# A change to a kernel

A Trainium2 kernel in raw Bass. Each change is traced through the code before it is run; then its result is given, and at the end why.

## The inputs

From the reference program:

~~~python
kernel_name = 'mk_vit_tower_d1_tok_img2048_r4_05d85d'
~~~

The reference program's inputs, by name, type and shape:

~~~text
x: float32 [32, 64, 64, 2]
L0_tok_A: float32 [64, 64, 64, 2]
L0_tok_B: float32 [64, 64, 2]
L0_tok_log_dt: float32 [64, 1]
L0_attn_wq: float32 [512, 512]
L0_attn_wk: float32 [512, 512]
L0_attn_wv: float32 [512, 512]
L0_attn_wo: float32 [512, 512]
L0_attn_fq1_w: float32 [32, 32]
L0_attn_fq1_b: float32 [32]
L0_attn_fq2_w: float32 [32, 32]
L0_attn_fq2_b: float32 [32]
L0_attn_fk1_w: float32 [32, 32]
L0_attn_fk1_b: float32 [32]
L0_attn_fk2_w: float32 [32, 32]
L0_attn_fk2_b: float32 [32]
L0_attn_norm_w: float32 [32]
L0_ffn_gate_w: float32 [512, 32]
L0_ffn_w_gate: float32 [32, 512, 192]
L0_ffn_w_up: float32 [32, 512, 192]
L0_ffn_w_down: float32 [32, 192, 512]
~~~

## The kernel

This version passes the check below. Parts that the changes do not touch are left out, as marked.

~~~python
import concourse.bass as bass
from concourse import mybir
from contextlib import ExitStack
def s4_attention_moe_tower(
    nc: bass.Bass,
    a_rows: bass.AP,
    a_cols: bass.AP,
    b_col: bass.AP,
    c_col: bass.AP,
    log_dt: bass.AP,
    wq_t: bass.AP,
    wk_t: bass.AP,
    wv_t: bass.AP,
    wo_t: bass.AP,
    feat_t: bass.AP,
    feat_b: bass.AP,
    norm_w: bass.AP,
    gate_w: bass.AP,
    w_in: bass.AP,
    w_down: bass.AP,
    out: bass.AP,
):
# ... lines 23 to 25 left out
    ALU = mybir.AluOpType
    ACT = mybir.ActivationFunctionType
    AX = mybir.AxisListType.X
    ds = bass.ds
    HEADS, NST, CH, L = 64, 64, 32, 512
    T, D = CH * HEADS, L
    KC = D // 128
    DK, NH = 32, 16
    CHUNK = HEADS
    HPC = 128 // DK
    E, TOPK = 32, 8
    CAP = 2 * (T * TOPK // E)
    SUBS, HPS = 4, 4
    HPI = SUBS * HPS
    K_TURNS = HEADS // HPI
    TPG = 2
    GT = TPG * 128
    GROUPS = T // GT
    INTER = 192
    GU = 2 * INTER
    WROW = KC * GU + D
    WSLOT = WROW + D
    WSLOTS = 4
    TPE = CAP // 128
    COLS = E * TPE
    NB = 8
    TILES = -(-(T * TOPK // 128 + E - 1) // NB) * NB
    XROW = D + E
    EPS = 1e-5
    SCALE = float(DK) ** -0.5
    ctx = ExitStack()
    with ctx:
        def sb(name, shape, dt=fp32):
            return ctx.enter_context(nc.sbuf_tensor(name, shape, dt))
        def sem(name):
            return ctx.enter_context(nc.semaphore(name))
        def sems(name, n):
            return [sem(f"{name}{i}") for i in range(n)]
        psum = [ctx.enter_context(nc.psum_tensor(f"bank{i}", [128, 512], fp32)) for i in range(8)]
        h0_dram = nc.dram_tensor("h0_dram", [CH, HEADS, KC, 128], fp32, kind="Internal").ap()
        h0_tok = h0_dram.rearrange("c h b l -> (c h) (b l)")
        x_dram = nc.dram_tensor("x_dram", [T + 128, XROW], fp32, kind="Internal").ap()
        slot_dram = nc.dram_tensor("slot_dram", [128 * COLS, 1], i32, kind="Internal").ap()
        hid = sb("hid", [128, T // 128, D])
        ident = sb("ident", [128, 128])
        tri = sb("tri", [128, 128])
        ones = sb("ones", [128, 128])
# ... lines 73 to 80 left out
        sgn = sb("sgn", [128, 1])
        ident_hi = sb("ident_hi", [128, HPS, NST])
        dtb = sb("dtb", [128, HEADS])
        hd = sb("hd", [128, HEADS])
# ... lines 85 to 111 left out
        until_i = sb("until_i", [1, E], i32)
        wts_sb = sb("wts_sb", [128, WSLOTS * WSLOT])
        idxc = [sb(f"idxc{i}", [128, 1], u32) for i in range(NB)]
        REGION = 26 * 1024
        region = sb("region", [128, REGION])
        used = [0]
        def carve(*shape):
            n = 1
            for s in shape:
                n *= s
            a = region[:, used[0]:used[0] + n]
            used[0] += n
            assert used[0] <= REGION, used[0]
            names = "abcd"[:len(shape)]
            if len(shape) == 1:
                return a
            spec = f"p ({' '.join(names)}) -> p {' '.join(names)}"
            return a.rearrange(spec, **{k: v for k, v in zip(names[1:], shape[1:])})
        RX = carve(HPI, 256)
        TY = carve(HPI, 256)
        st_rlo = carve(HPI, NST)
        st_rhi = carve(HPI, NST)
        st_tlo = carve(HPI, NST)
        st_thi = carve(HPI, NST)
        st_c = carve(HPI, CH)
        p2 = carve(HPI, NST)
        k_rows = carve(HPI, 128)
        used[0] = 0
        xn = carve(TPG, D)
        xT = carve(KC, GT)
        qb = carve(KC, GT)
        kb = carve(KC, GT)
        vb = carve(TPG, D)
        f1 = carve(2, GT)
        sT = carve(TPG, HPC, KC, CHUNK)
        sq = carve(2, TPG * KC * CHUNK)
        rt = carve(2, TPG * KC * CHUNK)
        ob = carve(2, TPG * KC * CHUNK)
        oT = carve(TPG, KC, 128)
        xn2 = carve(TPG, D)
        xT2 = carve(KC, GT)
        wqT = carve(KC, D)
        wkT = carve(KC, D)
        wvT = carve(KC, D)
        bst = carve(TPG, 6)
        mv = carve(TPG, 2)
        rstd = carve(TPG)
        rstd2 = carve(TPG)
        mx = carve(TPG)
        lg = carve(TPG, E)
        ex = carve(TPG, E)
        esum = carve(TPG)
        er = carve(TPG)
        pr = carve(TPG, E)
        top8 = carve(TPG, 8)
# ... lines 167 to 194 left out
        k_stR = sem("k_stR")
        k_mm = sems("k_mm", SUBS)
        k_r = sems("k_r", SUBS)
        k_t = sems("k_t", SUBS)
        k_ti = sems("k_ti", SUBS)
        k_own = sem("k_own")
        k_out = sem("k_out")
# ... lines 202 to 205 left out
        a_xn, a_xn2 = sem("a_xn"), sem("a_xn2")
        a_var, a_var2 = sem("a_var"), sem("a_var2")
        a_std, a_std2 = sem("a_std"), sem("a_std2")
        a_sq = sem("a_sq")
        a_on = sem("a_on")
# ... lines 211 to 219 left out
        a_idd = sem("a_idd")
        t_pe = sem("t_pe")
        t_dve = sem("t_dve")
        t_slots = sem("t_slots")
        f_win = sem("f_win")
        p_seen = sem("p_seen")
        pe_seen = sem("pe_seen")
        f_idx = sem("f_idx")
        f_xg = sems("f_xg", NB)
        f_xtf, f_xt = sem("f_xtf"), sem("f_xt")
        f_gu, f_sg, f_h = sem("f_gu"), sem("f_sg"), sem("f_h")
        f_htf, f_ht = sem("f_htf"), sem("f_ht")
        f_y, f_ye = sem("f_y"), sem("f_ye")
        f_done = sem("f_done")
        f_scat = sem("f_scat")
        SQ0, SQ1, SQ2, PL, KR0 = 0, 1, 2, 3, 4
        NKR = 7
        Y1 = KR0 + NKR
        FIN = Y1 + 3
        LEVELS = FIN + 1
        SQUARES = [lv for lv in range(Y1) if lv != PL]
        TURNED = range(Y1 - 1)
        k_order = []
        for n in range(LEVELS * SUBS):
            k_order.append(("mm", n // SUBS, n % SUBS))
            if n >= 2 and (n - 2) // SUBS in TURNED:
                k_order.append(("tr", (n - 2) // SUBS, (n - 2) % SUBS))
        def numbered(steps):
            return {step: n + 1 for n, step in enumerate(steps)}
        M_EV = numbered([(kind, lv) for kind, lv, u in k_order if u == 0])
        R_EV = [("x", -1)]
        for lv in range(Y1):
            R_EV += [("hi", lv), ("lo", lv)] if lv in SQUARES else [("lo", lv)]
            R_EV += [("x", lv)] if lv != SQ0 else []
        R_EV = numbered(R_EV + [("x", FIN)])
        T_EV = []
        for lv in range(Y1):
            T_EV += [("lo", lv)] if lv in SQUARES else []
            T_EV += [("t", lv)] if lv in TURNED else []
        T_EV = numbered(T_EV + [("y", Y1 + i) for i in range(3)])
        NM_EV, NR_EV, NT_EV = len(M_EV), len(R_EV), len(T_EV)
        C_W2 = 3 * HPC + 2
        T_DVE = 14
        def gathered(t, u):
            return 16 * (t // NB + 1) if isinstance(t, int) else (16 // NB) * (t - u) + 16
        def heads_of(u):
            return range(u * HPS, (u + 1) * HPS)
        def sub(u):
            return slice(u * HPS, (u + 1) * HPS)
        norm_o = ["N.0", "N.1"]
        products_o = [f"P.{j}" for j in range(TPG)]
        experts_in = [f"T2.{k}" for k in range(KC)] + ["LG"]
        def s_units(j):
            return [f"S.{j}.{i}" for i in range(HPC)]
        def attention_units(before):
            units = [f"T1.{k}" for k in range(KC)]
            units += norm_o if before else []
            units += ["Q.0", "Q.1", "Q.2"]
            units += products_o if before else []
            units += ["Q.3", "K.0", "K.1", "K.2"]
            units += experts_in if before else []
            units += ["K.3"]
            for m in range(KC):
                units += [f"FQ1.{m}", f"FQ2.{m}", f"FK1.{m}", f"FK2.{m}"]
            units += ["V.0"]
            units += ["POS"] if before else []
            units += ["V.1"] + s_units(0) + s_units(1) + ["O.0", "O.1"]
            return units
        class Part:
            def __init__(self, units, before, group):
                self.units, self.before, self.group = units, before, group
                self.at, self.uses = {}, [0] * 8
                for n, name in enumerate(units):
                    self.at[name] = (n % 8, self.uses[n % 8])
                    self.uses[n % 8] += 1
            def count(self, name, g):
                b, c = self.at[name]
                return b, (g - self.group) * self.uses[b] + self.before[b] + c
            def after(self, runs):
                return [x + runs * y for x, y in zip(self.before, self.uses)]
        a_first = Part(attention_units(False), [0] * 8, 0)
        a_group = Part(attention_units(True), a_first.after(1), 1)
        a_last = Part(norm_o + products_o + experts_in + ["POS"], a_group.after(GROUPS - 1), GROUPS)
        @block.sync
        def _(sp):
            sp.dma_start(dtb[:, :], log_dt[0, :].partition_broadcast(128)).then_inc(c_in, 16)
            sp.dma_start(bcol[:, :], b_col).then_inc(c_in, 16)
            def load_expert(e, slot):
                at = slot * WSLOT
                src = w_in[e] if isinstance(e, int) else w_in[ds(e, 1)].rearrange("a p n -> (a p) n")
                low = w_down[e] if isinstance(e, int) else w_down[ds(e, 1)].rearrange("a p n -> (a p) n")
                sp.dma_start(wts_sb[:, at:at + WROW], src).then_inc(f_win, 16)
                sp.dma_start(wts_sb[0:64, at + WROW:at + WSLOT], low).then_inc(f_win, 16)
            def load_turn(t):
                hs = ds(t * HPI, HPI) if not isinstance(t, int) else slice(t * HPI, (t + 1) * HPI)
                sp.dma_start(st_rlo, a_rows[:, hs, :]).then_inc(k_in, 16)
                sp.dma_start(st_rhi[0:64], a_rows[64:128, hs, :]).then_inc(k_in, 16)
                sp.dma_start(st_rhi[64:128], a_rows[0:64, hs, :]).then_inc(k_in, 16)
                sp.dma_start(st_tlo, a_cols[:, hs, :]).then_inc(k_in, 16)
                sp.dma_start(st_thi[0:64], a_cols[64:128, hs, :]).then_inc(k_in, 16)
                sp.dma_start(st_thi[64:128], a_cols[0:64, hs, :]).then_inc(k_in, 16)
                sp.dma_start(st_c, c_col[:, hs, :]).then_inc(k_in, 16)
            def store_turn(t):
                for u in range(SUBS):
                    sp.wait_ge(k_r[u], t * NR_EV + NR_EV)
                hs = ds(t * HPI, HPI) if not isinstance(t, int) else slice(t * HPI, (t + 1) * HPI)
                for b in range(KC):
                    sp.dma_start(h0_dram[:, hs, b, :], k_rows[32 * b:32 * b + 32]).then_inc(k_out, 16)
# ... lines 328 to 343 left out
            with sp.Fori(0, K_TURNS - 1) as it:
                nxt = sp.snap(it + 1)
                sp.wait_ge(k_ti[SUBS - 1], nxt)
                sp.wait_ge(k_stR, SUBS * it + SUBS)
                load_turn(nxt)
                store_turn(it)
# ... lines 350 to 381 left out
        def _(pool):
            own = [0]
            def link(ins):
                own[0] += 1
                ins.then_inc(c_poolx, 1)
                pool.wait_ge(c_poolx, own[0])
            link(pool.memset(ident[:, :], 0.0))
            link(pool.affine_select(out=ident[:, :], in_=ident[:, :], compare_op=ALU.not_equal, fill=1.0,
                                    base=0, pattern=[[-1, 128]], channel_multiplier=1))
            link(pool.memset(sgn[:, :], 1.0))
            link(pool.memset(sgn[0:64, :], -1.0))
            for q in range(HPS):
                last = pool.tensor_copy(ident_hi[:, q, :], ident[:, 64:128])
            last.then_inc(c_pool, 1)
            def first_t(it):
                pool.wait_ge(k_in, 112 * it + 112)
                for u in range(SUBS):
                    pool.wait_ge(k_mm[u], it * NM_EV + 1)
                    def dts(x, n):
                        return x[:, ds(it * HPI + u * HPS, HPS)].unsqueeze(2).to_broadcast([128, HPS, n])
                    pool.tensor_tensor(TY[:, sub(u), 0:64], st_tlo[:, sub(u), :], dts(hdn, NST), ALU.mult)
                    pool.tensor_tensor(TY[:, sub(u), 64:128], st_thi[:, sub(u), :], dts(hd, NST), ALU.mult)
                    pool.tensor_tensor(TY[:, sub(u), 128:160], st_c[:, sub(u), :], dts(hdn, CH), ALU.mult)\
                        .then_inc(k_ti[u], 1)
            pool.wait_ge(c_dve, 3)
            first_t(0)
            link(pool.memset(ones[:, :], 1.0))
            link(pool.affine_select(out=tri[:, :], in_=ones[:, :], compare_op=ALU.is_gt, fill=0.0,
                                    base=0, pattern=[[1, 128]], channel_multiplier=-1))
            link(pool.tensor_tensor(mask[0:64, :], tri[0:64, 0:64], ident[0:64, 0:64], ALU.add))
            link(pool.tensor_tensor(mask[64:128, :], tri[64:128, 64:128], ident[64:128, 64:128], ALU.add))
            link(pool.memset(head_mean[:, :], 0.0))
            for i in range(HPC):
# ... lines 415 to 423 left out
            link(pool.tensor_copy(ui[:, 0, :], mask[0:E, 0:E]))
            link(pool.tensor_copy(ui[:, 1, :], ident[0:E, 0:E]))
            link(pool.memset(blk[:, :, :], 0.0))
            pool.memset(epsc[:, :], EPS)
# ... lines 428 to 448 left out
            def gather(t, u):
                col = pool.value_load(step_i[1:2, ds(t, 1)], min_val=0, max_val=COLS)
                pool.tensor_copy(idxc[u][:, :], slots[:, ds(col, 1)].bitcast(u32)).then_inc(f_idx, 1)
                pool.wait_ge(f_idx, 1)
                pool.sem_inc(f_idx, -1)
                pool.indirect_dma_start(
                    out=xg[u], out_offset=None, in_=x_dram,
                    in_offset=bass.IndirectOffsetOnAxis(ap=idxc[u][:, 0:1], axis=0)).then_inc(f_xg[u], 16)
            def add_rows(t, u):
                pool.wait_ge(f_ye, t + 3)
                pool.sem_inc(p_seen, 1)
                pool.indirect_dma_start(
                    out=out, out_offset=bass.IndirectOffsetOnAxis(ap=idxc[u][:, 0:1], axis=0),
                    in_=ysb[u % 2], in_offset=None, compute_op=ALU.add).then_inc(f_scat, 16)
            def added(t):
                pool.wait_ge(f_scat, 16 * t + 16)
                pool.sem_inc(f_done, 1)
            for t in range(NB - 1):
                gather(t, t)
            def step(t, u):
                add_rows(t, u)
                if not isinstance(t, int) or t + NB - 1 < TILES:
                    gather(t + NB - 1, (u + NB - 1) % NB)
                added(t)
            with pool.Fori(0, TILES // NB - 1) as it:
                for u in range(NB):
                    step(NB * it + u, u)
            for t in range(TILES - NB, TILES):
                step(t, t % NB)
        @block.tensor
        def _(pe):
            for u in range(SUBS):
                pe.sem_inc(k_mm[u], 1)
            with pe.Fori(0, K_TURNS) as it:
                for kind, lv, u in k_order:
                    alpha = psum[2 * u][:, :].rearrange("p (q n) -> p q n", q=HPS)
                    beta = psum[2 * u + 1][:, :].rearrange("p (q n) -> p q n", q=HPS)
                    if kind == "tr":
                        pe.wait_ge(k_r[u], it * NR_EV + R_EV["lo", lv])
                        if lv in SQUARES:
                            pe.wait_ge(k_t[u], it * NT_EV + T_EV["lo", lv])
                        for q, h in enumerate(heads_of(u)):
                            last = pe.transpose(beta[:, q, :], RX[:, h, 0:128], ident[:, :])
                        last.then_inc(k_mm[u], 1)
                        continue
                    need_r = {SQ0: ("x", -1), SQ1: ("lo", SQ0)}.get(lv, ("x", min(lv - 1, Y1 - 1)))
                    pe.wait_ge(k_r[u], it * NR_EV + R_EV[need_r])
                    if lv == SQ0:
                        pe.wait_ge(k_ti[u], it + 1)
                    else:
                        need_t = ("t", lv - 1) if lv < Y1 else ("lo", lv - 1) if lv == Y1 else ("y", lv - 1)
                        pe.wait_ge(k_t[u], it * NT_EV + T_EV[need_t])
                    for q, h in enumerate(heads_of(u)):
                        Rm, Tm = RX[:, h, 0:128], TY[:, h, 0:128]
                        if lv == SQ0:
                            last = pe.matmul(alpha[:, q, 0:64], Tm, RX[:, h, 64:128], start=True, stop=True)
                        elif lv in (SQ1, SQ2):
                            last = pe.matmul(alpha[:, q, :], Tm, RX[:, h, 64:192], start=True, stop=True)
                        elif lv == PL:
                            last = pe.matmul(alpha[:, q, 0:64], Tm, RX[:, h, 128:192], start=True, stop=True)
                        elif lv < Y1:
                            n = 1 << (lv - KR0)
                            last = pe.matmul(alpha[:, q, 0:64 + n], Tm, RX[:, h, 64:128 + n], start=True, stop=True)
                            if lv == KR0:
                                last = pe.matmul(alpha[:, q, 96:128], Rm, TY[:, h, 128:160], start=True, stop=True)
                        elif lv < FIN:
                            c = 128 + CH * (lv - Y1)
                            last = pe.matmul(beta[:, q, 0:CH], Rm, TY[:, h, c:c + CH], start=True, stop=True)
                        else:
                            last = pe.matmul(alpha[:, q, :], TY[:, h, 128:256], RX[:, h, 128:256],
                                             start=True, stop=True)
                    last.then_inc(k_mm[u], 1)
            pe.wait_ge(c_pool, 2)
            pe.wait_ge(c_w, 16 * 3)
            pe.wait_ge(c_w2, 16 * C_W2)
            pe.wait_ge(c_dve, 5)
            for b in range(8):
                pe.sem_inc(a_free[b], 1)
            def attention(part, g):
                def bank(name):
                    b, n = part.count(name, g)
                    pe.wait_ge(a_free[b], n + 1)
                    return psum[b]
                def filled(ins, name):
                    ins.then_inc(a_full[part.at[name][0]], 1)
                def taken(name):
                    b, n = part.count(name, g)
                    pe.wait_ge(a_free[b], n + 2)
                def all_taken(names):
                    for name in {part.at[name][0]: name for name in names}.values():
                        taken(name)
                for name in part.units:
                    kind, *ix = name.split(".")
                    ix = [int(x) for x in ix]
                    ps = bank(name)
                    if kind in ("T1", "T2"):
                        k = ix[0]
                        if kind == "T1":
                            pe.wait_ge(a_xn, g + 1)
                        else:
                            pe.wait_ge(a_xn2, g)
                        src = xn if kind == "T1" else xn2
                        for j in range(TPG):
                            last = pe.transpose(ps[:, j * 128:(j + 1) * 128], src[:, j, k * 128:(k + 1) * 128],
                                                ident[:, :])
                    elif kind in ("Q", "K"):
                        m = ix[0]
                        wt = wqT if kind == "Q" else wkT
                        for k in range(KC):
                            if kind == "Q" and m == 0:
                                taken(f"T1.{k}")
                            last = pe.matmul(ps[:, 0:GT], wt[:, k, m * 128:(m + 1) * 128], xT[:, k, :],
                                             start=(k == 0), stop=(k == KC - 1))
                    elif kind == "V":
                        j = ix[0]
                        for k in range(KC):
                            last = pe.matmul(ps[:, :], xT[:, k, j * 128:(j + 1) * 128], wvT[:, k, :],
                                             start=(k == 0), stop=(k == KC - 1))
                    elif kind in ("FQ1", "FQ2", "FK1", "FK2"):
                        m = ix[0]
                        src = qb if kind[1] == "Q" else kb
                        if kind[2] == "1":
                            taken(f"{kind[1]}.{m}")
                        f = (0 if kind[1] == "Q" else 2) + int(kind[2]) - 1
                        last = pe.matmul(ps[:, 0:GT], blk[:, f, :], src[:, m, :], start=True, stop=True)
                    elif kind == "S":
                        j, i = ix
                        r = slice(DK * i, DK * i + DK)
                        for m in range(KC):
                            if j == 0 and i == 0:
                                taken(f"FQ2.{m}")
                                taken(f"FK2.{m}")
                            for q in range(2):
                                c = slice(j * 128 + q * CHUNK, j * 128 + (q + 1) * CHUNK)
                                last = pe.matmul(ps[q * CHUNK:(q + 1) * CHUNK, m * CHUNK:(m + 1) * CHUNK],
                                                 kb[r, m, c], qb[r, m, c], start=True, stop=True,
                                                 tile_position=(DK * i, q * CHUNK))
                    elif kind == "O":
                        q = ix[0]
                        rows = slice(q * CHUNK, (q + 1) * CHUNK)
                        for j in range(TPG):
                            all_taken([f"V.{j}"] + s_units(j))
                            pe.sem_inc(pe_seen, 1)
                            for m in range(KC):
                                c = (j * KC + m) * CHUNK
                                for i in range(HPC):
                                    h = HPC * m + i
                                    last = pe.matmul(ps[DK * i:DK * (i + 1), c:c + CHUNK],
                                                     vb[rows, j, h * DK:(h + 1) * DK], sT[rows, j, i, m, :],
                                                     start=True, stop=True, tile_position=(q * CHUNK, DK * i))
                    elif kind == "N":
                        pe.wait_ge(a_sq, 2 * (g - 1) + ix[0] + 1)
                        last = pe.matmul(ps[:, :], head_mean[:, :], sq[:, ix[0], :], start=True, stop=True)
                    elif kind == "P":
                        j = ix[0]
                        pe.wait_ge(a_on, 2 * g)
                        for k in range(KC):
                            last = pe.matmul(ps[:, :], oT[:, j, k, :], woT[:, k, :],
                                             start=(k == 0), stop=(k == KC - 1))
                    elif kind == "LG":
                        for j in range(TPG):
                            for k in range(KC):
                                if j == 0:
                                    taken(f"T2.{k}")
                                last = pe.matmul(ps[:, j * E:(j + 1) * E], xT2[:, k, j * 128:(j + 1) * 128],
                                                 gwT[:, k, :], start=(k == 0), stop=(k == KC - 1))
                    elif kind == "POS":
                        pe.wait_ge(a_sel, g)
                        for j in range(TPG):
                            o = ps[:, j * E:(j + 1) * E]
                            pe.matmul(o, tri[:, :], sel[:, j, :], start=True, stop=False)
                            for jj in range(j):
                                pe.matmul(o, ones[:, :], sel[:, jj, :], start=False, stop=False)
                            last = pe.matmul(o, ones[:, :], carry[:, :], start=False, stop=True)
                    filled(last, name)
            attention(a_first, 0)
# ... lines 625 to 627 left out
            pe.wait_ge(t_dve, 1)
            pe.matmul(psum[0][0:E, 0:128], carry[:, :], ones[:, :], start=True, stop=True).then_inc(t_pe, 1)
            pe.wait_ge(t_dve, 3)
            pe.matmul(psum[1][:, 0:2 * E], ntc[:, :], ui[:, :, :].rearrange("p a b -> p (a b)"),
                      start=True, stop=True).then_inc(t_pe, 1)
            pe.wait_ge(t_dve, 10)
            pe.transpose(psum[2][0:2, 0:128], step_t[:, 0, :], ident[:, :])
            pe.transpose(psum[2][0:2, 128:256], step_t[:, 1, :], ident[:, :]).then_inc(t_pe, 1)
            for x in (f_xtf, f_gu, f_htf, f_y):
                pe.sem_inc(x, 2)
            pe.wait_ge(t_dve, T_DVE)
            def turn_inputs(t, u):
                pe.wait_ge(f_xg[u], gathered(t, u))
                pe.wait_ge(f_xt, t + 1)
                ps = psum[u % 2]
                for k in range(KC):
                    last = pe.transpose(ps[:, k * 128:(k + 1) * 128], xg[u][:, k * 128:(k + 1) * 128], ident[:, :])
                last.then_inc(f_xtf, 1)
            def expert_of(t):
                e = pe.value_load(step_i[0:1, ds(t, 1)], min_val=0, max_val=E - 1)
                return e, weights_of(t)
            def weights_of(t):
                return pe.value_load(woff_i[0:1, ds(t, 1)], min_val=0, max_val=(WSLOTS - 1) * WSLOT)
            def gate_up(t, u, e, at):
                pe.wait_ge(f_win, 32 * e + 32)
                pe.wait_ge(f_xt, t + 3)
                pe.wait_ge(f_h, t + 1)
                ps = psum[2 + u % 2]
                for k in range(KC):
                    last = pe.matmul(ps[:, 0:GU], xgT[u % 2][:, k, :], wts_sb[:, ds(at + k * GU, GU)],
                                     start=(k == 0), stop=(k == KC - 1))
                last.then_inc(f_gu, 1)
            def turn_products(t, u):
                pe.wait_ge(f_h, t + 3)
                pe.wait_ge(f_ht, t + 1)
                ps = psum[4 + u % 2]
                pe.transpose(ps[:, 0:128], hg[u % 2][:, 0:128], ident[:, :])
                pe.transpose(ps[0:64, 128:256], hg[u % 2][:, 128:192], ident[:, :]).then_inc(f_htf, 1)
            def down(t, u, at):
                pe.wait_ge(f_ht, t + 3)
                pe.wait_ge(f_ye, t + 1)
                ps = psum[6 + u % 2]
                pe.matmul(ps[:, :], hT[u % 2][:, 0, :], wts_sb[:, ds(at + KC * GU, D)], start=True, stop=False)
                pe.matmul(ps[:, :], hT[u % 2][0:64, 1, :], wts_sb[0:64, ds(at + WROW, D)], start=False, stop=True)\
                    .then_inc(f_y, 1)
            def step(t, u):
# ... lines 674 to 676 left out
                    offset[u] = at
                if not known or 0 <= t - 2:
                    at_down = offset.pop((u - 2) % NB, None)
                    if at_down is None:
                        at_down = weights_of(t - 2)
                    down(t - 2, (u - 2) % NB, at_down)
                if not known or t + 1 < TILES:
                    turn_inputs(t + 1, (u + 1) % NB)
                if not known or 0 <= t - 1 < TILES:
                    turn_products(t - 1, (u - 1) % NB)
                if not known or 0 <= t < TILES:
                    gate_up(t, u, e, at)
            offset = {}
            for t in range(-1, NB):
                step(t, t % NB)
            offset.clear()
            with pe.Fori(1, TILES // NB - 1) as it:
                for u in range(NB):
                    step(NB * it + u, u)
            offset.clear()
            for t in range(TILES - NB, TILES + 2):
                step(t, t % NB)
        @block.scalar
        def _(act):
            act.wait_ge(c_in, 32)
            act.activation(hd[:, :], dtb[:, :], ACT.Exp).then_inc(c_exp, 1)
            with act.Fori(0, K_TURNS) as it:
                for n in range(FIN * SUBS + 2):
                    lv, u = (n - 2) // SUBS, (n - 2) % SUBS
                    if n >= 2 and lv in TURNED:
                        beta = psum[2 * u + 1][:, :].rearrange("p (q n) -> p q n", q=HPS)
                        act.wait_ge(k_mm[u], it * NM_EV + M_EV["tr", lv] + 1)
                        act.activation(TY[:, sub(u), 0:128], beta[:, :, :], ACT.Copy).then_inc(k_t[u], 1)
                    lv, u = n // SUBS, n % SUBS
                    if lv in SQUARES:
                        act.wait_ge(k_r[u], it * NR_EV + R_EV["hi", lv])
                        act.activation(RX[0:64, sub(u), 0:64], RX[64:128, sub(u), 64:128], ACT.Copy)\
                            .then_inc(k_t[u], 1)
                    elif Y1 <= lv < FIN:
                        beta = psum[2 * u + 1][:, :].rearrange("p (q n) -> p q n", q=HPS)
                        c = 128 + CH * (lv - Y1 + 1)
                        act.wait_ge(k_mm[u], it * NM_EV + M_EV["mm", lv] + 1)
                        act.activation(TY[:, sub(u), c:c + CH], beta[:, :, 0:CH], ACT.Copy).then_inc(k_t[u], 1)
            def root(x, var, std, n):
                act.wait_ge(var, n)
                act.activation(x, x, ACT.Sqrt, bias=epsc[:, 0:1]).then_inc(std, 1)
            def attention(part, g, has_next):
                def full(name):
                    b, n = part.count(name, g)
                    act.wait_ge(a_full[b], n + 1)
                    return psum[b]
                def taken(name):
                    b, n = part.count(name, g)
                    act.wait_ge(a_free[b], n + 2)
                def free(ins, name):
                    ins.then_inc(a_free[part.at[name][0]], 1)
                for name in part.units:
                    kind, *ix = name.split(".")
                    ix = [int(x) for x in ix]
                    if kind in ("T1", "T2"):
                        if name == "T2.0":
                            root(rstd2, a_var2, a_std2, g)
                        if kind == "T1" or ix[0] % 2 == 0:
                            dst = xT if kind == "T1" else xT2
                            free(act.activation(dst[:, ix[0], :], full(name)[:, 0:GT], ACT.Copy), name)
                    elif kind in ("Q", "K", "V"):
                        dst = {"Q": qb, "K": kb, "V": vb}[kind]
                        n = D if kind == "V" else GT
                        free(act.activation(dst[:, ix[0], :], full(name)[:, 0:n], ACT.Copy), name)
                        if name == f"K.{KC - 1}" and has_next:
                            root(rstd, a_var, a_std, g + 2)
                    elif kind in ("FQ1", "FK1"):
                        m = ix[0]
                        if m >= 1:
                            taken(f"FQ2.{m - 1}" if kind == "FQ1" else f"FK2.{m - 1}")
                        if kind == "FQ1":
                            last = act.activation(f1[:, 0, :], full(name)[:, 0:GT], ACT.Identity, bias=fbs[:, 0:1],
                                                  scale=SCALE)
                        else:
                            last = act.activation(f1[:, 1, :], full(name)[:, 0:GT], ACT.Identity, bias=fb[:, 2:3])
                        free(last, name)
                    elif kind == "O":
                        q = ix[0]
                        act.activation(sq[:, q, :], full(name)[:, :], ACT.Square).then_inc(a_sq, 1)
                        free(act.activation(ob[:, q, :], psum[part.at[name][0]][:, :], ACT.Copy), name)
                    elif kind == "N":
                        free(act.activation(rt[:, ix[0], :], full(name)[:, :], ACT.Sqrt, bias=epsc[:, 0:1]), name)
                    elif kind == "LG":
                        taken(name)
                        act.activation(ex, lg, ACT.Exp).then_inc(a_ex, 1)
            root(rstd, a_var, a_std, 1)
            attention(a_first, 0, True)
            with act.Fori(1, GROUPS - 1) as g:
                attention(a_group, g, True)
            attention(a_group, GROUPS - 1, False)
            attention(a_last, GROUPS, False)
            act.sem_inc(f_xt, 2)
            act.sem_inc(f_sg, 2)
            def inputs_out(t, u):
                act.wait_ge(f_xtf, t + 3)
                act.wait_ge(f_gu, t + 1)
                act.activation(xgT[u % 2], psum[u % 2][:, :].rearrange("p (a b) -> p a b", a=KC), ACT.Copy)\
                    .then_inc(f_xt, 1)
            def silu(t, u):
                act.wait_ge(f_gu, t + 3)
                act.wait_ge(f_h, t + 1)
                act.activation(sg[u % 2], psum[2 + u % 2][:, 0:INTER], ACT.Silu).then_inc(f_sg, 1)
            inputs_out(0, 0)
            with act.Fori(0, TILES // NB - 1) as it:
# ... lines 786 to 793 left out
        def _(dve):
# ... lines 795 to 801 left out
            OWN_K = 2 * SUBS
            with dve.Fori(0, K_TURNS) as it:
                own = [0]
                def link(ins):
                    own[0] += 1
                    ins.then_inc(k_own, 1)
                    dve.wait_ge(k_own, it * OWN_K + own[0])
                dve.wait_ge(k_in, 112 * it + 112)
                for u in range(SUBS):
                    dve.wait_ge(k_mm[u], it * NM_EV + 1)
                    def dts(x, n):
                        return x[:, ds(it * HPI + u * HPS, HPS)].unsqueeze(2).to_broadcast([128, HPS, n])
                    dve.tensor_tensor(RX[:, sub(u), 64:128], st_rhi[:, sub(u), :], dts(hds, NST), ALU.mult)\
                        .then_inc(k_own, 1)
                    dve.tensor_tensor(RX[:, sub(u), 0:64], st_rlo[:, sub(u), :], dts(hd, NST), ALU.mult)\
                        .then_inc(k_stR, 1)
                    own[0] += 1
                    dve.wait_ge(k_own, it * OWN_K + own[0])
                    dve.tensor_tensor(RX[:, sub(u), 128:192], RX[:, sub(u), 64:128], ident_hi[:, :, :], ALU.add)\
                        .then_inc(k_r[u], 1)
                for lv in range(LEVELS):
                    if Y1 <= lv < FIN:
                        continue
                    for u in range(SUBS):
                        alpha = psum[2 * u][:, :].rearrange("p (q n) -> p q n", q=HPS)
                        S = sub(u)
                        dve.wait_ge(k_mm[u], it * NM_EV + M_EV["mm", lv] + 1)
                        if lv == PL:
                            dve.scalar_tensor_tensor(RX[:, S, 64:128], alpha[:, :, 0:64], 2.0, p2[:, S, :],
# ... lines 831 to 835 left out
                            last = dve.tensor_copy(RX[:, S, 128:129],
                                                   bcol[:, ds(it * HPI + u * HPS, HPS)].unsqueeze(2))
                        elif lv == FIN:
                            if u == 0:
                                dve.wait_ge(k_out, 16 * KC * it + 16)
                            last = dve.tensor_copy(k_rows[:, S, :], alpha[:, :, :])
                        else:
                            dve.tensor_copy(RX[:, S, 64:128], alpha[:, :, 0:64]).then_inc(k_r[u], 1)
                            dve.tensor_scalar(RX[64:128, S, 0:64], alpha[0:64, :, 0:64], -1.0, None, ALU.mult)\
                                .then_inc(k_r[u], 1)
                            if lv == SQ0:
                                continue
                            if lv < PL:
                                last = dve.tensor_tensor(RX[:, S, 128:192], alpha[:, :, 64:128], RX[:, S, 128:192],
                                                         ALU.add)
                                if lv == SQ2:
                                    link(last)
                                    last = dve.scalar_tensor_tensor(p2[:, S, :], RX[:, S, 128:192], 2.0,
                                                                    ident_hi[:, :, :], ALU.mult, ALU.subtract)
                            else:
                                n = 1 << (lv - KR0)
                                last = dve.tensor_copy(RX[:, S, 128 + n:128 + 2 * n], alpha[:, :, 64:64 + n])
                                if lv == KR0:
                                    last = dve.tensor_tensor(TY[:, S, 128:160], alpha[:, :, 96:128],
                                                             TY[:, S, 128:160], ALU.add)
                        last.then_inc(k_r[u], 1)
# ... lines 862 to 868 left out
            def bc(x, n):
                return x.unsqueeze(2).to_broadcast([128, x.shape[1], n])
            def tile_of(g, j):
                if isinstance(g, int):
                    return hid[:, g * TPG + j, :]
                return hid[:, ds(g * TPG + j, 1), :].rearrange("p a d -> p (a d)")
            def attention(part, g, has_next):
                own = [0]
                def link(ins):
                    own[0] += 1
                    ins.then_inc(a_own, 1)
                    dve.wait_ge(a_own, own[0])
                def full(name):
                    b, n = part.count(name, g)
                    dve.wait_ge(a_full[b], n + 1)
                    return psum[b]
                def taken(name):
                    b, n = part.count(name, g)
                    dve.wait_ge(a_free[b], n + 2)
                def free(ins, name):
                    ins.then_inc(a_free[part.at[name][0]], 1)
                def variances(r, var):
                    for j in range(TPG):
                        last = dve.bn_aggr(mv[:, j, :], bst[:, j, :])
                    link(last)
                    dve.tensor_copy(r, mv[:, :, 1:2].rearrange("p a b -> p (a b)")).then_inc(var, 1)
                def normalise(dst, gg, j, r):
                    return dve.tensor_scalar(dst[:, j, :], tile_of(gg, j), mv[:, j, 0:1], r[:, j:j + 1],
                                             ALU.subtract, ALU.mult)
                def norm_before():
                    for j in range(TPG):
                        last = dve.bn_stats(bst[:, j, :], tile_of(g - 1, j))
                    link(last)
                    variances(rstd2, a_var2)
                    dve.wait_ge(a_std2, g)
                    link(dve.reciprocal(rstd2, rstd2))
                    dve.wait_ge(a_xst, 16 * g)
                    dve.memset(spare[:, 0:1], 0.0)
                    for j in range(TPG):
                        last = normalise(xn2, g - 1, j, rstd2)
                    last.then_inc(a_xn2, 1)
# ... lines 910 to 1021 left out
            def listed(ins):
                n[0] += 1
                ins.then_inc(t_dve, 1)
                dve.wait_ge(t_dve, n[0])
# ... lines 1026 to 1055 left out
            def results_out(t, u):
                dve.wait_ge(f_y, t + 3)
                dve.wait_ge(f_done, t + 1)
                dve.tensor_copy(ysb[u % 2], psum[6 + u % 2][:, :]).then_inc(f_ye, 1)
            def products_out(t, u):
                dve.wait_ge(f_htf, t + 3)
                dve.wait_ge(f_y, t + 1)
                dve.tensor_copy(hT[u % 2][:, 0, :], psum[4 + u % 2][:, 0:128])
                dve.tensor_copy(hT[u % 2][0:64, 1, :], psum[4 + u % 2][0:64, 128:256]).then_inc(f_ht, 1)
            def products(t, u):
                e = dve.value_load(step_i[0:1, ds(t, 1)], min_val=0, max_val=E - 1)
                dve.wait_ge(f_xg[u], gathered(t, u))
                dve.wait_ge(f_htf, t + 1)
                dve.wait_ge(f_sg, t + 3)
                dve.scalar_tensor_tensor(hg[u % 2], psum[2 + u % 2][:, INTER:GU], xg[u][:, ds(e + D, 1)],
                                         sg[u % 2], ALU.mult, ALU.mult).then_inc(f_h, 1)
            def step(t, u):
                known = isinstance(t, int)
                if not known or 0 <= t - 2:
                    results_out(t - 2, (u - 2) % NB)
                if not known or 0 <= t - 1 < TILES:
                    products_out(t - 1, (u - 1) % NB)
                if not known or t < TILES:
                    products(t, u)
# ... lines 1080 to 1086 left out
_NAMES = ["a_rows", "a_cols", "b_col", "c_col", "log_dt", "wq_t", "wk_t", "wv_t", "wo_t", "feat_t", "feat_b",
          "norm_w", "gate_w", "w_in", "w_down"]
def kernel(**inputs):
# ... lines 1090 to 1094 left out
    A, B, X = x["L0_tok_A"], x["L0_tok_B"], x["x"]
    def chunks(w):
        return w.reshape(4, 128, w.shape[1]).transpose(1, 0, 2)
# ... lines 1098 to 1118 left out
    for name in _NAMES:
        a = np.ascontiguousarray(host[name])
        arrays[f"in_{name}"] = a
        args.append(nc.dram_tensor(f"in_{name}", a.shape, mb.dt.from_np(a.dtype), kind="ExternalInput").ap())
    out = nc.dram_tensor("out_0", [2048 + 128, 512], mb.dt.from_np(np.dtype("float32")), kind="ExternalOutput").ap()
# ... lines 1124 to 1127 left out
~~~

## The check

Each version is built for the chip and then run in the instruction-level simulator with its race detector on. The run must end, and the outputs must be finite and agree with the reference within bounds. A version can fail by a data race, a semaphore race, a deadlock, NaN or inf, wrong values, a read of memory that it has not written, or a refusal by the build. The simulator fills memory that was never written with NaN and refuses most reads of bytes that still belong to an earlier tile.

## Change 1, to the kernel above

~~~diff
--- before.py
+++ after.py
@@ -274,13 +274,12 @@
         def attention_units(before):
             units = [f"T1.{k}" for k in range(KC)]
             units += norm_o if before else []
-            units += ["Q.0", "Q.1", "Q.2"]
+            units += ["Q.0", "Q.1", "Q.2", "Q.3"]
             units += products_o if before else []
-            units += ["Q.3", "K.0", "K.1", "K.2"]
-            units += experts_in if before else []
-            units += ["K.3"]
+            units += ["K.0", "K.1", "K.2", "K.3"]
             for m in range(KC):
                 units += [f"FQ1.{m}", f"FQ2.{m}", f"FK1.{m}", f"FK2.{m}"]
+                units += experts_in if before and m == 0 else []
             units += ["V.0"]
             units += ["POS"] if before else []
             units += ["V.1"] + s_units(0) + s_units(1) + ["O.0", "O.1"]
~~~

### Trace

1. Hunk, one place (`attention_units`). `Q.3` moves ahead of `P.0`, `P.1`. `K.3` joins `K.0`–`K.2`. `experts_in` (`T2.0`–`T2.3`, `LG`) moves from before `K.3` to after `FK2.0`. The list drives PE, ACT and DVE order, the bank map `n % 8`, and the counts of `a_free`/`a_full`. No shape, buffer or semaphore is added.

2. Bank counts. Old `True` list: T1 0–3, N 4–5, Q.0–2 6–8, P 9–10, Q.3 11, K.0–2 12–14, T2 15–18, LG 19, K.3 20, F units 21–36, V.0 37, POS 38, V.1 39, S 40–47, O 48–49. New: Q.0–3 6–9, P 10–11, K 12–15, FQ1.0–FK2.0 16–19, T2 20–23, LG 24, remaining F 25–36, then the same. Both hold 50 units; `uses` stays 7,7,6,6,6,6,6,6. `Part` recomputes `at` for every engine, so counts agree. The `False` list is T1, Q.0–3, K.0–3, F units as before, so `a_first` does not change; neither does `a_last`.

3. Do the moved PE units still find their inputs? `Q.3` needs `xT`, whose copies were awaited at `Q.0` by `taken(f"T1.{k}")`. `FQ1.0` waits `taken("Q.0")`, `FK1.0` waits `taken("K.0")`. `LG` waits each `taken(f"T2.{k}")`. `POS` at 38 still follows `LG`. Data order holds.

4. Can ACT's wait at `LG`, `taken(name)`, hold up the FQ pairs? `FQ1.0` and `FK1.0` precede it in every queue. `FQ1.1` at ACT waits `taken("FQ2.0")`, an earlier unit. No cycle arises from `f1`.

5. The ACT queue also has two roots bound to names. At `T2.0`: `root(rstd2, a_var2, a_std2, g)`. At `K.3`: `if name == f"K.{KC - 1}" and has_next: root(rstd, a_var, a_std, g + 2)`. Formerly unit 15 preceded unit 20, so the `rstd2` root came first. Now `K.3` is unit 15 and `T2.0` unit 20: ACT must see `a_var >= g + 2` before it can give `a_std2 = g`. The Trainium skill states that the ScalarE queue is strict FIFO, so the second root cannot pass the first.

6. Who supplies `a_var`? DVE, through `variances`, which always writes `mv`. `norm_before` is printed whole: `variances(rstd2, a_var2)`, then `dve.wait_ge(a_std2, g)`, then `normalise(xn2, ...)`, which reads `mv[:, j, 0:1]`. DVE therefore stops inside `norm_before` until ACT has run the `T2.0` root.

7. Could the next group's variances run before `norm_before` on DVE? If only the statistics came first, `norm_before` would overwrite `mv` before the next group's normalise used the means. If that whole norm came first in the old order, it would need `a_std = g + 2`, which ACT issued only after the `T2.0` root, itself waiting for `a_var2` from the later `norm_before`; the old order would have hung. So with the old list DVE had to finish `norm_before` before the next norm's statistics.

8. Does that DVE order survive? The calls are in left-out lines of `attention`. If `norm_before` hangs on the products (`P.1`, unit 11, which completes the residual), it still precedes anything at `K.3` or later. Calls bound to `T2.0` or later, with the next norm at `K.3` or at another unit now ahead of it, would swap together with ACT. That remains open on the printed lines.

9. Trip g=1 with `norm_before` first. `a_first` has already driven the root for `a_var = 2`. DVE raises `a_var2` to 1 and waits for `a_std2 >= 1`. ACT copies K.0–K.3 and waits for `a_var >= 3`. DVE would raise that only after `norm_before`. ACT never reaches `T2.0`; PE passes `K.3`, then FQ1.0 and FK1.0 fill banks that ACT never drains, and it stalls. The cycle is ACT `a_var` → DVE `a_std2` → ACT. No other printed engine increments `a_std2`.

10. Is the last group exempt? `GROUPS - 1` = 7 has `has_next` False, so its `K.3` root is skipped; trips 1 to 6 have it, so the first loop trip already meets the cycle.

11. Weighing: banks and inputs close by recomputed counts and `taken` waits. The reversed pair of roots leaves a circular wait, schedule-independent if DVE normalises after the products as its data flow suggests. The left-out DVE dispatch is the one reservation. A hang in the first attention loop trip is the forecast.

Verdict before the run: it deadlocks (chance of passing: 23 in 100).

### Result

The version deadlocked.

~~~text
DeadlockException: Deadlock detected!
simulate(): machine quiescent with 11 timeline(s) still parked — deadlock:
  Core 0: ACT waits for DVE, DVE waits for ACT.
  The program has branches, so an instruction said to be still to come may never run.
  Core 0: ACT is stuck at I-4896 (Activation, kernel.py:721): a_var (Sem147) is 2 and must be >= 3. DVE I-5655 (TensorCopy, kernel.py:893) would add 1, but comes 13 instructions after I-5619, where DVE is stuck.
  Core 0: DVE is stuck at I-5619 (Reciprocal, kernel.py:903): a_std2 (Sem150) is 0 and must be >= 1. ACT I-4906 (Activation, kernel.py:721) would add 1, but comes 5 instructions after I-4896, where ACT is stuck; 2 more instructions would add to it.
  Core 0: PL is stuck at I-516 (EventSemaphore, just before kernel.py:436): a_s8 (Sem160) is 0 and must be >= 1. DVE I-5754 (TensorScalarPtr, kernel.py:1009) would add 1, but comes 68 instructions after I-5619, where DVE is stuck; 2 more instructions would add to it.
  Core 0: SP is stuck at I-6748 (FusedRegOps, just before kernel.py:365): a_xn2 (Sem146) is 0 and must be >= 1. DVE I-5626 (TensorScalarPtr, ker
~~~

## Trying a fix

Steps 5 and 9 found this cycle. ACT's `K.3` root holds at `a_var` 2, needing 3; DVE's reciprocal holds at `a_std2` 0, needing 1. With DVE's order kept, a repair must issue the `rstd2` root first. `a_first` has no `T2.0`, so it keeps its `K.3` root. The message's last line is cut.

~~~diff
--- before.py
+++ after.py
@@ -736,4 +736,6 @@
                         if name == "T2.0":
                             root(rstd2, a_var2, a_std2, g)
+                            if has_next:
+                                root(rstd, a_var, a_std, g + 2)
                         if kind == "T1" or ix[0] % 2 == 0:
                             dst = xT if kind == "T1" else xT2
@@ -743,5 +745,5 @@
                         n = D if kind == "V" else GT
                         free(act.activation(dst[:, ix[0], :], full(name)[:, 0:n], ACT.Copy), name)
-                        if name == f"K.{KC - 1}" and has_next:
+                        if name == f"K.{KC - 1}" and has_next and "T2.0" not in part.units:
                             root(rstd, a_var, a_std, g + 2)
                     elif kind in ("FQ1", "FK1"):
~~~

ACT now reaches `T2.0` after copies that need no DVE result beyond the residual, releases `norm_before`, then takes the next variances, which the message places 13 instructions behind DVE's reciprocal. Each group still issues one `rstd` root, so `a_std` counts hold. The risk is left-out DVE work: expert selection or the next normalise, if bound to a unit name whose order against `LG` changed, could hide a second cycle. The short distance of 13 favours a pass. Chance of passing: 69 in 100.

The patched version passed the check.

The run confirms that both roots at `T2.0`, `rstd2` first, cure the hang; the patched version was not run on a chip. The change's unit list stays whole. The forecast's "Each group still issues one `rstd` root" is false: `GROUPS - 1` passes `has_next` False and issues none. The next group's root gives up its place ahead of the `FQ1.0` and `FK1.0` copies. An `rstd2` root at `K.3`, ahead of that root, was not tried; whether it would serve depends on left-out DVE lines.

## Why change 1 failed

In the passing kernel `T2.0` was unit 15 and `K.3` unit 20, and that order alone kept the `rstd2` root ahead of the next group's `rstd` root. The deciding rule is from the Trainium skill's PSUM and tensor-engine pages: ScalarE and VectorE queues are strict FIFO, so neither engine can pass its wait. Hence a chip would hang on the same waits (not run).

The trace in hindsight. Step 5 decided it, with steps 6 and 9. One detail is imprecise. Step 9 says PE stalls because units "fill banks that ACT never drains". By the code the stop is `pe.wait_ge(a_xn2, g)` at `T2.0`: its bank 4 was last used by `K.0`, already drained, and the units before it reuse banks of `Q.2`, `Q.3`, `P.0` and `P.1` (the `P` drains are left out). Steps 7 and 8 had to infer the DVE call order, because the calls are in left-out lines. The message settles that `norm_before` comes first, and the pass of the patched version shows that the left-out DVE calls hide no second cycle under the new list.

To carry over. When a reorder of a shared unit list moves names that other engines key side work to, list the extra instructions bound to each moved name and check whether their new order on a FIFO queue still matches the producer's order.
